# A change to a kernel

A Trainium2 kernel in raw Bass. Each change is traced through the code before it is run; then its result is given, and at the end why.

## The kernel

This version passes the check below. Parts that the changes do not touch are left out, as marked.

~~~python
from contextlib import ExitStack
import concourse.bass as bass
from concourse import mybir
F32 = mybir.dt.float32
F32R = mybir.dt.float32r
ALU = mybir.AluOpType
ACT = mybir.ActivationFunctionType
AX = mybir.AxisListType.X
P = 128
D = 256
KT = D // P
G = 4
W4 = G * P
H = 8
HD = D // H
HA = HD + 1
# ... lines 17 to 21 left out
HEAD_GROUPS = ((0, 3), (3, 3), (6, 2))
# ... lines 23 to 29 left out
def build(nc, x, adj, wq, bq, wk, bk, wv, bv, wo, bo, g1, b1, g2, b2, wf1, bf1, wf2, bf2,
          w1, as1, ad1, lg1, lb1, w2, as2, ad2, lg2, lb2, out):
    NG = x.shape[0]
    NC = NG // G
# ... lines 34 to 36 left out
    with ctx:
# ... lines 38 to 57 left out
        bo_bc, bf2_bc, c1_bc, c2_bc = (sb(n, [P, D]) for n in ("bo_bc", "bf2_bc", "c1_bc", "c2_bc"))
# ... lines 59 to 81 left out
        def overlay(base, limit):
            at = [base]
            def alloc(name, shape, dt=F32):
                t = nc.alloc_sbuf_tensor_at(name, shape, dt, offset=at[0])
# ... lines 86 to 88 left out
                at[0] += (n + 31) // 32 * 32
                assert at[0] <= limit, name
# ... lines 91 to 154 left out
        CA, CB, CC, CD = 0, NC, 2 * NC, 3 * NC
# ... lines 156 to 175 left out
        ln_st, ln_mv, ln_ve, ln_rs, ln_xn, ln_t, ln_xh, ln_xl = (
            sem(n) for n in ("ln_st", "ln_mv", "ln_ve", "ln_rs", "ln_xn", "ln_t", "ln_xh", "ln_xl"))
        ln_mr = sem("ln_mr")
        ln_nm = sem("ln_nm")
# ... lines 180 to 189 left out
        c_xb, d_xb = sem("c_xb"), sem("d_xb")
# ... lines 191 to 193 left out
        c_pp, c_o, c_ev, c_rec, c_att, c_x = (sem(n) for n in ("c_pp", "c_o", "c_ev", "c_rec", "c_att", "c_x"))
# ... lines 195 to 199 left out
        d_q, d_ft, d_fc, d_pp, d_o, d_rec, d_y = (sem(n) for n in ("d_q", "d_ft", "d_fc", "d_pp", "d_o", "d_rec", "d_y"))
        y_out = [sem("y_out0"), sem("y_out1")]
        C_START, Y_START = 1, 16
        EPS = {CA: eps_l0, CB: eps_l0, CC: eps_l1, CD: eps_l1}
        def nm_count(c, first):
            return c if first == CA else c - (CC - NC)
# ... lines 206 to 232 left out
        def _(dve):
            def stats(c, i, g):
                dve.bn_stats(st[:, g, :], xs(i, g)).then_inc(ln_st, 1)
            def aggr(c):
                for g in range(G):
                    dve.bn_aggr(mv[:, g, :], st[:, g, :]).then_inc(ln_mv, 1)
            def normalise(c, i, graphs=range(G)):
                dve.wait_ge(ln_rs, c + 1)
                wait_for(dve, ln_t, c * KT)
                for g in graphs:
                    dve.tensor_scalar(xn[:, g, :], xs(i, g), mv[:, g, 0:1], rstd[:, g:g + 1],
                                      ALU.subtract, ALU.mult).then_inc(ln_xn, 1)
# ... lines 245 to 248 left out
            def block_turn(c):
                dve.wait_ge(ln_xn, (c + 1) * G)
# ... lines 251 to 283 left out
            for g in range(G):
                stats(0, 0, g)
            dve.wait_ge(ln_st, G)
            aggr(0)
            setup_at["constants"] = steps[0]
            normalise(0, 0)
# ... lines 290 to 342 left out
            def setup_scores(layer):
# ... lines 344 to 349 left out
                if layer == 0:
                    for t in range(2):
                        for at, side, first_head in ((t, 0, 0), (66 + t, 0, 2), (64 + t, 1, 0), (2 + t, 1, 2)):
                            done(dve.tensor_scalar(wst[:, :, at:at + 33:32], wag[:, 0, side, :, 4 * t + first_head:4 * t + first_head + 2],
                                                   -0.8, None, ALU.mult))
                        for at, first_head in ((64 + t, 0), (2 + t, 2)):
                            heads = slice(4 * t + first_head, 4 * t + first_head + 2)
                            done(dve.tensor_tensor(wc[:, 0, :, at:at + 33:32], wa[:, 0, 0, :, heads], wa[:, 0, 1, :, heads], ALU.add))
                    for at in (8, 72):
                        done(dve.tensor_scalar(wst[:, :, at:at + H], wag[:, 0, 1], -1.0, None, ALU.mult))
# ... lines 360 to 375 left out
            def setup_constants():
# ... lines 377 to 382 left out
                done(dve.tensor_copy(c2_bc[:], F[0][:, D:2 * D]))
# ... lines 384 to 415 left out
            def a_stats(i, half, par, graphs):
# ... lines 417 to 424 left out
                for n in graphs:
                    stats(i + CA + 1, 0 if final else i + 1, n)
            def a_step(i, half, par):
                first, tail = (isinstance(i, int) and i == n for n in (0, NC))
                for pp in range(2):
# ... lines 430 to 459 left out
                    if pp == 0 and not tail:
                        a_stats(i, half, par, (2, 3))
                        dve.wait_ge(ln_st, (i + CA + 2) * G)
                    if back:
                        a_resid(*((i - 2, 2) if pp == 0 else (i - 1, 0)), s - 2)
                    if pp == 0 and not tail:
                        aggr(i + CA + 1)
# ... lines 467 to 474 left out
            def b_step(i, half, par):
                final = isinstance(i, int) and i == NC - 1
                c = CC if final else CB + 1 if i == 0 else i + CB + 2
                for f in range(FT):
                    if f == 1 and i != NC - 2:
                        dve.wait_ge(ln_st, (c + 1) * G)
                    if f == 6 and i == 0:
                        dve.wait_ge(ln_st, (CB + 3) * G)
                    dve.wait_ge(b_gh, i * FT + f + 1)
                    dve.tensor_tensor(gl[:, f, :], gf[f % 2][:], gh[:, f, :].bitcast(F32), ALU.subtract).then_inc(b_gl, 1)
                    if f == 0:
                        dve.wait_ge(*((b_x, G) if final else (a_x, (i + 2) * G)))
                        for g in range(G):
                            if i != NC - 2:
                                stats(c, c % NC, g)
                    if f == 1 and i != NC - 2:
                        aggr(c)
                    if final and f == 2:
                        setup_constants()
                    if f == 3 and (i == 0 or final):
                        normalise(c, c % NC)
                        if i == 0:
                            block_turn(c)
                    if f == 5 and i == 0:
                        for g in range(G):
                            stats(CB + 2, 2, g)
                    if f == 6 and i == 0:
                        aggr(CB + 2)
                    if final and f == 5:
                        dve.wait_ge(b_x, 3 * G)
                        dve.wait_ge(ln_mv, (CC + 1) * G)
                        for g in range(G):
                            stats(CC + 1, 1, g)
                    if final and f == 6:
                        dve.wait_ge(ln_st, (CC + 2) * G)
                        dve.wait_ge(ln_xn, (CC + 1) * G)
                        aggr(CC + 1)
                    if final and f == 7:
                        dve.wait_ge(ln_mv, (CC + 2) * G)
                        for g in range(G):
                            stats(CC + 2, 2, g)
                if final:
                    ln_lo(i + CB + 1)
                for g in range(G):
                    if g == 2 and not final:
                        turned_lo(i + CB + 1)
                        if i < NC - 2:
                            dve.wait_ge(ln_xl, (i + CB + 2) * KT)
                            normalise(i + CB + 2, i + 2)
# ... lines 524 to 556 left out
            def far_stats(i):
# ... lines 558 to 560 left out
                dve.wait_ge(ln_mv, c * G)
                if wraps:
                    dve.wait_ge(c_x, C_START + (nxt + 1) * G)
                for g in range(G):
                    stats(c, nxt, g)
# ... lines 566 to 575 left out
            def c_recip(i, par):
                dve.wait_ge(c_ev, i * len(HEAD_GROUPS) + len(HEAD_GROUPS))
                wait_for(dve, c_att, i * G + C_START)
# ... lines 579 to 595 left out
            def d_norms(i, half, par, first, last):
                if first == 0:
                    dve.wait_ge(y_out[par], half * 16 + Y_START)
                dve.wait_ge(d_o, i * G + last + 1)
                dve.reciprocal(crec[:, first:last + 1, 0:1], BK[:, 4 * par + first:4 * par + last + 1, D:D + 1]).then_inc(d_rec, 1)
                dve.wait_ge(d_rec, i * 3 + min(first, 2) + 1)
                for g in range(first, last + 1):
                    dve.wait_ge(d_xb, i * G + g + 1)
                    dve.scalar_tensor_tensor(out=y_sb[par][:, g, :], in0=BK[:, 4 * par + g, 0:D], scalar=crec[:, g, 0:1],
                                             in1=xs(i, g), op0=ALU.mult, op1=ALU.add).then_inc(d_y, 1)
            def d_lo(i, par, kt):
                dve.wait_ge(ln_xh, (i + CD) * KT + kt + 1)
                dve.tensor_tensor(xld[par][:, kt, :], ln_bank(i, par, kt), xhd[par][:, kt, :].bitcast(F32), ALU.subtract).then_inc(ln_xl, 1)
            def c1_step(i, half, par):
                back = not (isinstance(i, int) and i == 0)
                if back:
                    dve.wait_ge(c_bq, i)
                    hb_out(i - 1, 1 - par, 1)
                    c_scale(i - 1, 0)
                    c_scale(i - 1, 1)
                if back:
                    row_minima(i)
                if back:
                    c_scale(i - 1, 2)
                    c_scale(i - 1, 3)
                dve.wait_ge(ln_st, (i + CC + 3) * G)
                dve.wait_ge(ln_nm, nm_count(i + CC + 1, CC))
                if back:
                    row_shifts(i)
                aggr(i + CC + 2)
                if back and not (isinstance(i, int) and i == 1):
                    c_recip(i - 2, par)
                if back:
                    c_scale(i - 1, 4)
                    c_scale(i - 1, 5)
                if back:
                    row_limits(i, par)
                if back:
                    c_scale(i - 1, 6)
                    c_scale(i - 1, 7)
                lo_part(i + 1, 1 - par)
                dve.wait_ge(c_bq, i + 1)
                hb_out(i, par, 0)
                far_stats(i)
            chunks(dve, b_step)
            dve.wait_ge(b_x, NG)
            looped(dve, c1_step, tail=4)
            last = (NC - 1) % 2
# ... lines 644 to 654 stand in the diff
                back, old = at >= 1, at >= 2
# ... lines 656 to 675 stand in the diff
                if back:
                    d_norms(*prev, 0, 0)
                if more and at >= 1:
                    d_lo(i + 1, 1 - par, 0)
                if i == 0:
                    d_cap(i)
                if back:
                    d_norms(*prev, 1, 1)
                if more and at >= 1:
                    d_lo(i + 1, 1 - par, 1)
            chunks(dve, c2_step)
            d_cap(NC - 1)
            d_norms(NC - 2, NC // 2 - 1, 0, 2, 3)
            d_scale(NC - 1, 1)
            d_norms(NC - 1, NC // 2 - 1, 1, 0, 0)
            d_norms(NC - 1, NC // 2 - 1, 1, 1, 1)
            d_norms(NC - 1, NC // 2 - 1, 1, 2, 3)
        @block.sync
        def _(sp):
            def gate(sem, value):
                if isinstance(value, int) and value <= 0:
                    return
                sp.wait_ge(sem, value)
                sp.sem_inc(sp_gates, 1)
            def kp(w):
                return w.rearrange("(k p) n -> p k n", p=P)
            def load_adj(i, par):
                blocks = adj[bass.ds(i * G, G)].rearrange("g (r p) (c n) -> c p g r n", p=32, n=32)
                for c in range(4):
                    sp.dma_start(adj_in[par][c * 32:(c + 1) * 32].rearrange("p g (r n) -> p g r n", n=32),
                                 blocks[c]).then_inc(adj_ld[par], 16)
            def keep_adj(i, par):
                gate(adj_t, i + 1)
                sp.dma_start(adj_kept[bass.ds(i, 1)].rearrange("o p n -> p (o n)"), adj_tr[par][:]).then_inc(adj_st[par], 16)
            def load_a(i, half, par):
                gate(x_in[par], half * 16)
                sp.dma_start(x_all[:, bass.ds(i * G * D, G * D)].rearrange("p (g d) -> p g d", d=D),
                             x[bass.ds(i * G, G)].rearrange("g p d -> p g d")).then_inc(x_in[par], 16)
                gate(adj_t, i - 1)
                load_adj(i, par)
                if isinstance(i, int) and i == 0:
                    for w, name in ((wq, "wq"), (wk, "wk"), (wv, "wv")):
                        sp.dma_start(stage[name][:], kp(w)).then_inc(w_qkv, 16)
                    sp.dma_start(stage["wo"][:], kp(wo)).then_inc(w_out, 16)
                if isinstance(i, int) and i == 1:
                    sp.wait_ge(w_cols, 16 * len(first_cols))
                    for w, name in ((wf1, "wf1"), (wf2, "wf2")):
                        sp.dma_start(stage[name][:], kp(w)).then_inc(w_ff, 16)
            def a_step(i, half, par):
                if not (isinstance(i, int) and i == NC - 1):
                    load_a(i + 1, half + par, 1 - par)
# ... lines 727 to 769 left out
            sp.wait_ge(y_out[1], Y_START + 16 * (NC // 2))
        @block.gpsimd
        def _(pool):
            pool.sem_inc(c_att, C_START)
            pool.sem_inc(c_x, C_START)
            pool.memset(ident[:], 0.0).then_inc(s_ident, 1)
            pool.memset(neg_half[:], -0.5).then_inc(s_ident, 1)
            pool.memset(eps_l0[:], 1e-5).then_inc(s_ident, 1)
            pool.memset(eps_l1[:], 1e-6).then_inc(s_ident, 1)
            pool.memset(zero_g[:], 0.0).then_inc(s_ident, 1)
            pool.wait_ge(s_ident, 5)
            pool.affine_select(out=ident[:], in_=ident[:], compare_op=ALU.not_equal, fill=1.0, base=0,
                               pattern=[[-1, P]], channel_multiplier=1).then_inc(s_ident, 1)
            for r in range(2):
                pool.memset(v_sb[r][:], 1.0).then_inc(s_clear, 1)
            def add_bias(i, first, bias, signal):
                for g in range(G):
                    if first == CD and g == 2 and i > 1:
                        pool_cap(i - 1)
                    pool.wait_ge(ln_xn, (i + first) * G + G)
                    pool.tensor_tensor(xs(i, g), xs(i, g), bias[:], ALU.add).then_inc(signal, 1)
            def pool_cap(i):
                pool.wait_ge(d_ex, i * 3 + 1)
                pool.tensor_scalar(b_row[:], b_row[:], ROW_LIMIT, None, ALU.min).then_inc(d_cp, 1)
            def setup_gain(name, gain_at):
                w = stage[name]
                pool.wait_ge(w_late, 16 * (len(later_cols) + 2))
                pool.tensor_tensor(scaled[name][:], w[:],
                                   cols[:, gain_at:gain_at + KT].unsqueeze(2).to_broadcast([P, KT, w.shape[2]]),
                                   ALU.mult).then_inc(setup_pool, 1)
            def setup_lo(name, from_stage, hi_step):
                hi, lo = whl[name]
                n_out = stage[name].shape[2]
                pool.wait_ge(setup_act, hi_step)
                pool.tensor_tensor(lo[:, :, 0:n_out], (stage if from_stage else scaled)[name][:],
                                   hi[:, :, 0:n_out].bitcast(F32), ALU.subtract).then_inc(setup_pool, 1)
            def rstd_of(c, eps):
                pool.wait_ge(ln_mv, c * G + G)
                pool.tensor_tensor(ve[:], mv[:, :, 1], eps[:], ALU.add).then_inc(ln_ve, 1)
                pool.wait_ge(ln_ve, c + 1)
                pool.tensor_tensor(rstd[:], ve[:], neg_half[:], ALU.pow).then_inc(ln_rs, 1)
            def neg_mean_of(c, first):
                pool.wait_ge(ln_rs, c + 1)
                pool.tensor_tensor(ve[:], mv[:, :, 0], rstd[:], ALU.mult).then_inc(ln_mr, 1)
                pool.wait_ge(ln_mr, nm_count(c, first))
                pool.tensor_tensor(neg_mr[:], zero_g[:], ve[:], ALU.subtract).then_inc(ln_nm, 1)
                pool.wait_ge(ln_nm, nm_count(c, first))
            rstd_of(0, EPS[CA])
# ... lines 818 to 823 stand in the diff
                            residual_share(i - 2, par)
                    if first == CB:
                        add_bias(i, CB, bf2_bc, b_xb)
                    if first == CA and not (isinstance(i, int) and i == 0):
                        add_bias(i, CA, bo_bc, a_xb)
                    if first == CD:
                        add_bias(i, CD, c2_bc, d_xb)
                        if not (isinstance(i, int) and i >= NC - 2):
                            pool.wait_ge(ln_xn, (i + CD + 2) * G)
                            rstd_of(i + CD + 2, EPS[CD])
                            neg_mean_of(i + CD + 2, CD)
                    elif first == CC:
                        pool.wait_ge(ln_xn, (i + CC + 2) * G)
                        rstd_of(i + CC + 2, EPS[CC])
                        neg_mean_of(i + CC + 2, CC)
                    elif first == CB:
                        for c in ((CB + 1, CB + 2) if i == 0 else () if i == NC - 2 else (CC,) if i == NC - 1 else (i + CB + 2,)):
                            pool.wait_ge(ln_xn, c * G)
                            rstd_of(c, EPS[CC if c == CC else CB])
                    else:
                        pool.wait_ge(ln_xn, (i + first + 1) * G)
                        rstd_of(i + first + 1, EPS[first + NC] if final else EPS[first])
                        neg_mean_of(i + first + 1, first)
                    if first == CA and isinstance(i, int) and i == 0:
                        pool.wait_ge(w_ff, 32)
                        setup_gain("wf1", 10)
                        pool.wait_ge(setup_dve, setup_at["biases"])
                        add_bias(0, CA, bo_bc, a_xb)
                    if first == CA and isinstance(i, int) and i == 1:
                        setup_lo("wf1", False, 1)
                        setup_lo("wf2", True, 2)
                    if first == CB and isinstance(i, int) and i == 0:
                        pool.wait_ge(w_l1, 16 * 6)
                        setup_gain("w1", 24)
                        setup_gain("w2", 28)
                    if first == CB and isinstance(i, int) and i == 1:
                        setup_lo("w1", False, 3)
                        setup_lo("w2", False, 4)
                    if first == CC and not (isinstance(i, int) and i < 2):
                        residual_sum(i - 2)
                def residual_share(i, par):
                    for g in range(G):
                        pool.wait_ge(c_rec, i + 1)
                        wait_for(pool, c_x, i * G + C_START)
                        pool.tensor_tensor(atc[:, g, :].rearrange("p (h d) -> p h d", d=HD),
                                           o_sb[par][:, g, :].rearrange("p (h c) -> p h c", c=HA)[:, :, 0:HD],
                                           crec[:, g, :].unsqueeze(2).to_broadcast([P, H, HD]), ALU.mult).then_inc(c_att, 1)
                def residual_sum(i):
                    for g in range(G):
                        pool.wait_ge(c_xb, i * G + g + 1)
                        pool.wait_ge(c_att, i * G + g + 1 + C_START)
                        pool.tensor_tensor(xs(i, g), atc[:, g, :], xs(i, g), ALU.add).then_inc(c_x, 1)
                if first == CB:
                    pool.wait_ge(a_x, NG)
                    pool.memset(sd[:], 0.0).then_inc(d_clear, 1)
                    for r in range(2):
                        pool.memset(hc[r][:, :, D:D + 1], 1.0).then_inc(d_clear, 1)
                if first == CC:
                    pool.wait_ge(setup_dve, setup_at["all"])
                    pool.wait_ge(ln_xn, (CC + 1) * G)
                    rstd_of(CC + 1, EPS[CC])
                    neg_mean_of(CC + 1, CC)
                (looped if first == CC else chunks)(pool, norms)
# ... lines 887 to 892 stand in the diff
        def _(act):
            def load_columns(vectors, signal):
                for vec, at in vectors:
                    n = vec.shape[0] // P
                    with nc.allow_non_contiguous_dma("a vector as columns"):
                        act.dma_start(cols[:, at:at + n], vec.rearrange("(k p) -> p k", p=P)).then_inc(signal, 16)
            load_columns(first_cols, w_cols)
            for dst, r in ((bo_bc, bo), (bf2_bc, bf2)):
                act.dma_start(dst[:], r.partition_broadcast(P)).then_inc(w_late, 16)
            load_columns(later_cols, w_late)
            def setup_hi(name, from_stage, after_pool):
                act.wait_ge(setup_pool, after_pool)
                act.wait_ge(w_ff, 32)
                act.activation(whl[name][0][:, :, 0:stage[name].shape[2]], (stage if from_stage else scaled)[name][:],
                               ACT.Copy).then_inc(setup_act, 1)
            def ln_hi(c):
                for kt in range(KT):
                    act.wait_ge(ln_t, c * KT + kt + 1)
                    act.activation(xh[:, kt, :], F[kt][:], ACT.Copy).then_inc(ln_xh, 1)
            def turned_hi(c):
                act.wait_ge(ln_ld, (c - CB) * 256)
                for kt in range(KT):
                    act.activation(by_graph(xh[:, kt, :]), turned_rows(kt), ACT.Copy).then_inc(ln_xh, 1)
            def a_adj(i, par):
                act.wait_ge(adj_t, i + 1)
                act.activation(ft_sb[par][:].rearrange("p g n -> p (g n)"), adj_tr[par][:], ACT.Exp,
                               bias=exp_bias[:, 0:1], scale=2.0).then_inc(a_et, 1)
            def a_qk_out(i, par, n):
                dst = (q_sb, k_sb)[n // 2][par][:, n % 2, :]
                act.wait_ge(a_qk, i * 4 + n + 1)
                act.activation(dst, F[(n + 1) % 2][:], ACT.Identity, bias=bcol[:, n:n + 1],
                               scale=LOGIT_SCALE if n < 2 else 1.0).then_inc(a_qkev, 1)
            def a_v_out(i, par, n):
                act.wait_ge(a_v, i * 2 + n + 1)
                for e in range(2):
                    r = act.activation(v_sb[par][:, (2 * n + e) * H * HA:(2 * n + e + 1) * H * HA].rearrange("p (h c) -> p h c", c=HA)[:, :, 0:HD],
                                       F[1 - n][:, e * D:(e + 1) * D].rearrange("p (h c) -> p h c", c=HD), ACT.Copy)
                r.then_inc(a_vev, 1)
            def a_exps(sp, r):
                if r % 2 == 0:
                    act.wait_ge(a_nm, sp * 2 + (r // 2 + 1))
                for q in range(4):
                    j = 4 * r + q
                    e = act.activation(e_sb[:, j, :], LE[:, r, q, :], ACT.Exp, bias=nmx[:, j:j + 1], scale=1.0)
                e.then_inc(a_e, 1)
            def a_att_copy(s):
                act.wait_ge(a_at, s + 1)
                wait_for(act, a_wo, s)
                act.activation(att_t[:], AT_ps, ACT.Copy).then_inc(a_ac, 1)
            def normalise(i, first, graphs):
                if isinstance(i, int) and i == NC - 1:
                    if first == CD:
                        return
                    nxt = 0
                else:
                    nxt = i + 1
                c = i + first + 1
                act.wait_ge(ln_nm, nm_count(c, first))
                act.wait_ge(ln_t, c * KT)
                for g in graphs:
                    act.activation(xn[:, g, :], xs(nxt, g), ACT.Identity, scale=rstd[:, g:g + 1],
                                   bias=neg_mr[:, g:g + 1]).then_inc(ln_xn, 1)
            def a_step(i, half, par):
                first, tail = (isinstance(i, int) and i == n for n in (0, NC))
                for pp in range(2):
# ... lines 958 to 975 left out
                    if pp == 1 and not tail:
                        normalise(i, CA, (0, 1))
# ... lines 978 to 992 left out
                    if not tail:
                        if pp == 0:
                            a_qk_out(i, par, 2)
                        else:
                            normalise(i, CA, (2, 3))
# ... lines 998 to 1006 left out
            def b_step(i, half, par):
# ... lines 1008 to 1023 left out
                if isinstance(i, int) and i == NC - 1:
                    act.activation(warm[:], zero_g[:], ACT.Exp)
                    normalise(0, CC, range(G))
# ... lines 1027 to 1032 left out
            def c1_step(i, half, par):
                back = not (isinstance(i, int) and i == 0)
                if back:
                    normalise(i, CC, range(G))
                    far_minima(i)
                if back and not (isinstance(i, int) and i == 1):
                    c_out_copy(i - 2, par, 1)
                    c_out_copy(i - 2, par, 2)
# ... lines 1041 to 1046 left out
                if back:
                    c_out_copy(i - 1, 1 - par, 0)
# ... lines 1049 to 1061 left out
                act.wait_ge(r_sh, i + 1)
                wait_for(act, r_c, i)
                for g in range(G):
                    r = act.activation(row_e[:, g * P:(g + 1) * P], ROWS_PS[:, g * P:(g + 1) * P], ACT.Exp, bias=row_sh[:, g:g + 1],
                                       scale=row_sign[:, 0:1])
                r.then_inc(r_e, 1)
            def inverse_rows(i, par, t):
                act.wait_ge(r_c, i + 1)
                wait_for(act, r_q, i * 2 - 1 + t)
                for to, of in ((0, 64), (64, 0)):
                    r = act.activation(inv[t][to:to + 64, :], row_c[par][of:of + 64, :], ACT.Copy, scale=half_row[of:of + 64, t:t + 1])
                r.then_inc(r_inv[t], 1)
            def d_hi(i, par, kt):
                act.wait_ge(ln_t, (i + CD) * KT + kt + 1)
                act.activation(xhd[par][:, kt, :], ln_bank(i, par, kt), ACT.Copy).then_inc(ln_xh, 1)
            def d_h_out(i, par, g):
                act.wait_ge(d_h, i * G + g + 1)
                act.activation(hc[par][:, g, 0:D], BK[:, 4 * par + g, 0:D], ACT.Copy).then_inc(d_hc, 1)
            def d_columns(i, par, n):
                act.wait_ge(d_h, i * G + 2 * n + 2)
                act.activation(sd[:, :, 64 * n:64 * n + 64:32],
                               BK[:, 4 * par + 2 * n:4 * par + 2 * n + 2, D:D + 2].rearrange("p g k -> p k g"), ACT.Copy).then_inc(d_sd, 1)
            def d_exps(i, par):
                for n, (dst, at, scale) in enumerate(((b_row, 0, 0.8), (e_row, P, 1.0), (f_row, P, 0.2))):
                    act.wait_ge(d_tb, i + 1)
                    wait_for(act, d_ft, i)
                    act.activation(dst[:], T_ps[par][:, at:at + P], ACT.Exp, bias=turn_bias[:, n:n + 1], scale=scale).then_inc(d_ex, 1)
            def d_f_out(i, par):
                act.wait_ge(d_ft, i + 1)
                wait_for(act, d_pp, i * G)
                act.activation(f_col[:], FC_ps[par], ACT.Copy).then_inc(d_fc, 1)
            def bq_out(i, par):
                act.wait_ge(r_t, i + 1)
                wait_for(act, c_o, (i - 1) * H)
                row = ROWS_PS[:].rearrange("p (g c) -> p g c", c=P)[:, :, 8:8 + H]
                act.activation(bq_sb[par][:], row, ACT.Copy).then_inc(c_bq, 1)
                act.activation(hb_view(par)[:, :, :, HD], row, ACT.Copy).then_inc(c_one, 1)
            def c_out_copy(i, par, k):
                first, heads = HEAD_GROUPS[k]
                if k == 0:
                    wait_for(act, c_att, (i - 1) * G + C_START)
                act.wait_ge(c_o, i * H + first + heads)
                act.activation(o_sb[par][:, :, first * HA:(first + heads) * HA],
                               BK[:, 4 + (par + k) % 2, 0:G * heads * HA].rearrange("p (g c) -> p g c", g=G), ACT.Copy).then_inc(c_ev, 1)
            act.activation(warm[:], zero_g[:], ACT.Gelu)
            act.wait_ge(a_x, NG)
            for r in range(2):
                act.wait_ge(adj_st[r], NC // 2 * 16)
# ... lines 1110 to 1121 stand in the diff
            def c2_step(i, half, par):
                back = not (isinstance(i, int) and i == 0)
                more = back and not (isinstance(i, int) and i == NC - 1)
                if back:
                    normalise(i, CD, (0, 1))
                d_h_out(i, par, 0)
                if back:
                    normalise(i, CD, (2,))
                d_h_out(i, par, 1)
                d_columns(i, par, 0)
                if back:
                    d_f_out(i - 1, 1 - par)
                    normalise(i, CD, (3,))
                d_h_out(i, par, 2)
                d_columns(i, par, 1)
                d_h_out(i, par, 3)
                if more:
                    d_hi(i + 1, 1 - par, 0)
                    d_hi(i + 1, 1 - par, 1)
                d_exps(i, par)
            chunks(act, c2_step)
            d_f_out(NC - 1, 1)
        @block.tensor
        def _(pe):
            def three(dst, w_hi, w_lo, m_hi, m_lo, start, stop):
                pe.matmul(dst, w_hi, m_hi, start=start, stop=False)
                pe.matmul(dst, w_hi, m_lo, start=False, stop=False)
                return pe.matmul(dst, w_lo, m_hi, start=False, stop=stop)
            def wide(dst, name, at):
                hi, lo = whl[name]
                for kt in range(KT):
                    r = three(dst, hi[:, kt, at:at + P], lo[:, kt, at:at + P], xh[:, kt, :], xl[:, kt, :], kt == 0, kt == KT - 1)
                return r
            def tall(dst, name, g, start, par=0):
                hi, lo = whl[name]
                for kt in range(KT):
                    n = slice(g * P, (g + 1) * P)
                    pe.matmul(dst, xhd[par][:, kt, n], hi[:, kt, :], start=start and kt == 0, stop=False, skip_group_check=True)
                    pe.matmul(dst, xld[par][:, kt, n], hi[:, kt, :], start=False, stop=False, skip_group_check=True)
                    r = pe.matmul(dst, xhd[par][:, kt, n], lo[:, kt, :], start=False, stop=(kt == KT - 1), skip_group_check=True)
                return r
            def ln_turn(c, banks=F):
                pe.wait_ge(ln_xn, c * G + G)
                for kt in range(KT):
                    for g in range(G):
                        r = pe.transpose(banks[kt][:, g * P:(g + 1) * P], xn[:, g, kt * P:(kt + 1) * P], ident[:])
                    r.then_inc(ln_t, 1)
            def bias_column(dst, w, m, b_at):
# ... lines 1170 to 1228 left out
            def a_av(s, sp, i, par, pp, g):
# ... lines 1230 to 1232 left out
                for h in range(H):
                    j, at = 4 * (h % 4) + 2 * g + h // 4, ((2 * pp + g) * H + h) * HA
                    for c in range(4):
                        rows = slice(c * HD, (c + 1) * HD)
                        m = pe.matmul(O_ps[rows, h, :], pt_sb[pp][:, j, rows], v_sb[par][:, at:at + HA],
# ... lines 1238 to 1347 left out
            def d_ln_turn(i, par, kt):
                pe.wait_ge(ln_xn, (i + CD) * G + G)
                pe.wait_ge(ln_xl, (i + CD) * KT)
# ... lines 1351 to 1364 left out
            def ratios(i, par, t):
                pe.wait_ge(r_inv[t], i + 1)
                wait_for(pe, c_pp, i * H + 4 * t)
                for g in range(G):
                    n = slice(g * P, (g + 1) * P)
                    for r in range(4):
                        rows = slice(r * 32, r * 32 + 4)
                        m = pe.matmul(BK[:, r, n], inv[t][rows, n], row_c[par][rows, n], start=True, stop=True, tile_position=(r * 32, 0))
                m.then_inc(r_q, 1)
            def c_av(i, par, h):
                k = h // 3
                first, heads = HEAD_GROUPS[k]
                pe.wait_ge(c_pp, i * H + h + 1)
                if h == 0:
                    pe.wait_ge(c_hb, i * 2 + 2)
                    pe.wait_ge(c_one, i + 1)
                if h == first:
                    wait_for(pe, c_ev, i * len(HEAD_GROUPS) + (k - 1))
                for g in range(G):
                    at = (g * heads + h - first) * HA
                    for c in range(4):
                        rows = slice(c * HD, (c + 1) * HD)
                        r = pe.matmul(BK[rows, 4 + (par + k) % 2, at:at + HA], pp[h][:, g, rows],
                                      hb[par][:, (g * H + h) * HA:(g * H + h + 1) * HA],
                                      start=True, stop=True, tile_position=(0, c * HD))
                r.then_inc(c_o, 1)
            def c_h_out(g, par):
                r = tall(F[g // 2][:, (g % 2) * D:(g % 2 + 1) * D], "w1", g, g % 2 == 0, par)
                if g % 2 == 1:
                    r.then_inc(c_h, 1)
            def c1_step(i, half, par):
                back = not (isinstance(i, int) and i == 0)
                far = back and not (isinstance(i, int) and i == 1)
                if back:
                    pe.wait_ge(ln_xl, (i + CC) * KT + 2)
                    ratios(i - 1, 1 - par, 0)
                    pe.wait_ge(c_hb, i * 2)
                    c_st(i, 0, par)
                    c_st(i, 1, par)
                if far:
                    for h in range(4, H):
                        c_av(i - 2, par, h)
                if back:
                    ratios(i - 1, 1 - par, 1)
                c_h_out(0, par)
                c_h_out(1, par)
                if back:
                    c1_turn(i + 1)
                else:
                    pe.wait_ge(b_x, NG)
                row_turn(i, par)
                if back:
                    for h in range(4):
                        c_av(i - 1, 1 - par, h)
                pe.wait_ge(c_one, i + 1)
                c_h_out(2, par)
                c_h_out(3, par)
            pe.wait_ge(a_x, NG)
            pe.wait_ge(setup_act, 2)
            pe.wait_ge(setup_pool, 3)
            chunks(pe, b_step)
            pe.wait_ge(setup_act, 4)
# ... lines 1427 to 1443 stand in the diff
                dst, n = BK[:, 4 * par + g, 0:D + 2], slice(g * P, (g + 1) * P)
                pe.wait_ge(ln_xh, (i + CD) * KT + KT)
                wait_for(pe, d_y, (i - 2) * G + (g + 1))
                for kt in range(KT):
                    pe.matmul(dst, xhd[par][:, kt, n], hi[:, kt, :], start=(kt == 0), stop=False)
                    pe.matmul(dst, xhd[par][:, kt, n], lo[:, kt, :], start=False, stop=False)
            def d_h_lo(i, par, g):
                hi = whl["w2"][0]
                dst, n = BK[:, 4 * par + g, 0:D + 2], slice(g * P, (g + 1) * P)
                for kt in range(KT):
                    pe.wait_ge(ln_xl, (i + CD) * KT + kt + 1)
                    r = pe.matmul(dst, xld[par][:, kt, n], hi[:, kt, :], start=False, stop=(kt == KT - 1))
                r.then_inc(d_h, 1)
            def d_h_pair(i, par, g):
                d_h_hi(i, par, g)
                d_h_hi(i, par, g + 1)
                d_h_lo(i, par, g)
                d_h_lo(i, par, g + 1)
            def d_turn(i, par):
                pe.wait_ge(d_sd, i * 2 + 2)
                pe.wait_ge(d_hc, i * G + 3)
                for k in range(2):
                    r = pe.transpose(T_ps[par][:, k * P:(k + 1) * P], sd[:, k, :], ident[:])
                r.then_inc(d_t, 1)
            def d_outer(i, par):
                pe.wait_ge(d_cp, i + 1)
                pe.wait_ge(d_ex, i * 3 + 3)
                pe.wait_ge(d_hc, i * G + G)
                if not (isinstance(i, int) and i == NC - 1):
                    pe.wait_ge(ln_xl, (i + CD + 1) * KT + KT)
                for g in range(G):
                    row = slice(g * 32, g * 32 + 1)
                    r = pe.matmul(BK[:, 4 * par + g, 0:P], e_row[row, :], b_row[row, :], start=True, stop=True, tile_position=(g * 32, 0))
                r.then_inc(d_q, 1)
                pe.matmul(FC_ps[par], f_row[:], ident[:, 0:P:32], start=True, stop=True).then_inc(d_ft, 1)
            def d_av(i, par, g):
                pe.wait_ge(d_pp, i * G + g + 1)
                pe.matmul(BK[:, 4 * par + g, 0:D + 1], pp[0][:, g, :], hc[par][:, g, :], start=True, stop=True).then_inc(d_o, 1)
# ... lines 1482 to 1487 stand in the diff
                d_h_pair(i, par, 2)
                if back:
                    d_av(i - 1, 1 - par, 0)
                d_turn(i, par)
                if more:
                    d_ln_turn(i + 1, 1 - par, 0)
                    d_ln_turn(i + 1, 1 - par, 1)
                if back:
# ... lines 1496 to 1502 stand in the diff
            for g in range(G):
                d_av(NC - 1, last, g)
_INS = ['x', 'adj', 'L0_gnn_Wq', 'L0_gnn_bq', 'L0_gnn_Wk', 'L0_gnn_bk', 'L0_gnn_Wv', 'L0_gnn_bv', 'L0_gnn_Wo', 'L0_gnn_bo',
        'L0_gnn_g1', 'L0_gnn_b1', 'L0_gnn_g2', 'L0_gnn_b2', 'L0_gnn_Wf1', 'L0_gnn_bf1', 'L0_gnn_Wf2', 'L0_gnn_bf2',
        'L1_gnn_W1', 'L1_gnn_a_src1', 'L1_gnn_a_dst1', 'L1_gnn_g1', 'L1_gnn_b1',
        'L1_gnn_W2', 'L1_gnn_a_src2', 'L1_gnn_a_dst2', 'L1_gnn_g2', 'L1_gnn_b2']
def kernel(**inputs):
    import numpy as _np
    import concourse.bacc as _bacc
    from concourse import mybir as _mybir
    from concourse.bass_utils import run_bass_kernel_spmd as _run
    nc = _bacc.Bacc("TRN2", target_bir_lowering=False, num_devices=1)
    arrays, args = {}, []
    for name in _INS:
        a = _np.ascontiguousarray(inputs[name])
        arrays[f"in_{name}_dram"] = a
        args.append(nc.dram_tensor(f"in_{name}_dram", a.shape, _mybir.dt.from_np(a.dtype), kind="ExternalInput").ap())
    args.append(nc.dram_tensor("out_0_dram", inputs["x"].shape, _mybir.dt.float32, kind="ExternalOutput").ap())
    build(nc, *args)
    r = _run(nc, [arrays], core_ids=[0])
    return r.results[0]["out_0_dram"]
~~~

## The check

Each version is built for the chip and then run in the instruction-level simulator with its race detector on. The run must end, and the outputs must be finite and agree with the reference within bounds. A version can fail by a data race, a semaphore race, a deadlock, NaN or inf, wrong values, a read of memory that it has not written, or a refusal by the build. The simulator fills memory that was never written with NaN and refuses most reads of bytes that still belong to an earlier tile.

## Change 1, to the kernel above

~~~diff
--- before.py
+++ after.py
@@ -644,11 +644,17 @@
             hb_out(NC - 1, last, 1)
             for h in range(4):
                 c_scale(NC - 1, h)
+            dve.wait_ge(ln_nm, nm_count(CD + 1, CD))
+            dve.wait_ge(ln_st, (CD + 3) * G)
+            aggr(CD + 2)
             c_recip(NC - 2, 1 - last)
             for h in range(4, H):
                 c_scale(NC - 1, h)
             d_lo(1, 1, 0)
             d_lo(1, 1, 1)
+            dve.wait_ge(ln_mv, (CD + 3) * G)
+            for g in range(G):
+                stats(CD + 3, 3, g)
             c_recip(NC - 1, last)
             def c2_step(i, half, par):
                 at = i if isinstance(i, int) else 2
@@ -656,20 +662,20 @@
                 more, ahead, far = (not (isinstance(i, int) and i >= NC - n) for n in (1, 2, 3))
                 older = (i - 2, half - 1, par)
                 prev = (i - 1, half - (1 - par), 1 - par)
-                if ahead:
+                if ahead and i > 0:
                     dve.wait_ge(ln_nm, nm_count(i + CD + 1, CD))
                     dve.wait_ge(ln_st, (i + CD + 3) * G)
                 if old:
                     d_norms(*older, 2, 3)
-                if ahead:
+                if ahead and i > 0:
                     aggr(i + CD + 2)
-                if far:
+                if far and i > 0:
                     dve.wait_ge(ln_mv, (i + CD + 3) * G)
                     stats(i + CD + 3, i + 3, 0)
                     stats(i + CD + 3, i + 3, 1)
                 if back:
                     d_scale(i - 1, 1 - par)
-                if far:
+                if far and i > 0:
                     stats(i + CD + 3, i + 3, 2)
                     stats(i + CD + 3, i + 3, 3)
                 d_bias(i, par)
@@ -818,6 +824,8 @@
             for first, last in ((CA, NC - 1), (CB, NC - 1), (CC, NC - 1), (CD, NC - 1)):
                 def norms(i, half, par, first=first):
                     final = isinstance(i, int) and i == NC - 1
+                    if first == CD and i == 0:
+                        return
                     if first == CC:
                         add_bias(i, CC, c1_bc, c_xb)
                         if not (isinstance(i, int) and i < 2):
@@ -887,6 +895,10 @@
                 if first == CC:
                     residual_share(NC - 2, NC % 2)
                     residual_sum(NC - 2)
+                    add_bias(0, CD, c2_bc, d_xb)
+                    pool.wait_ge(ln_xn, (CD + 2) * G)
+                    rstd_of(CD + 2, EPS[CD])
+                    neg_mean_of(CD + 2, CD)
                     residual_share(NC - 1, (NC - 1) % 2)
                     residual_sum(NC - 1)
         @block.scalar
@@ -1110,12 +1122,12 @@
             chunks(act, b_step)
             looped(act, c1_step)
             last = (NC - 1) % 2
+            normalise(0, CD, range(G))
             c_out_copy(NC - 2, 1 - last, 1)
             c_out_copy(NC - 2, 1 - last, 2)
-            normalise(0, CD, range(G))
-            c_out_copy(NC - 1, last, 0)
             d_hi(1, 1, 0)
             d_hi(1, 1, 1)
+            c_out_copy(NC - 1, last, 0)
             c_out_copy(NC - 1, last, 1)
             c_out_copy(NC - 1, last, 2)
             act.wait_ge(d_clear, 3)
@@ -1427,17 +1439,15 @@
             pe.wait_ge(setup_pool, 7)
             looped(pe, c1_step)
             last = (NC - 1) % 2
+            for h in range(4, H):
+                c_av(NC - 2, 1 - last, h)
             pe.wait_ge(ln_xl, (CD + 1) * KT)
             ratios(NC - 1, last, 0)
-            for h in range(4, H):
-                c_av(NC - 2, 1 - last, h)
-            ratios(NC - 1, last, 1)
-            for h in range(4):
-                c_av(NC - 1, last, h)
             pe.wait_ge(c_hb, NC * 2)
             d_ln_turn(1, 1, 0)
             d_ln_turn(1, 1, 1)
-            for h in range(4, H):
+            ratios(NC - 1, last, 1)
+            for h in range(H):
                 c_av(NC - 1, last, h)
             def d_h_hi(i, par, g):
                 hi, lo = whl["w2"]
@@ -1482,6 +1492,8 @@
             def c2_step(i, half, par):
                 back = not (isinstance(i, int) and i == 0)
                 more = back and not (isinstance(i, int) and i == NC - 1)
+                if i == 1:
+                    pe.wait_ge(c_ev, NC * len(HEAD_GROUPS))
                 d_h_pair(i, par, 0)
                 if back:
                     d_outer(i - 1, 1 - par)
@@ -1496,7 +1508,6 @@
                     for g in range(1, G):
                         d_av(i - 1, 1 - par, g)
             pe.wait_ge(c_pp, NC * H)
-            pe.wait_ge(c_ev, NC * len(HEAD_GROUPS))
             pe.wait_ge(d_clear, 3)
             chunks(pe, c2_step)
             d_outer(NC - 1, last)
~~~

### Trace

**Step 1. The diff, hunk by hunk.**
- DVE tail: `aggr(CD + 2)` and `stats(CD + 3, 3, g)`, with their waits, move out of `c2_step(0)`. They touch `mv`, `st`, `xs(3)`, `ln_mv`, `ln_st`.
- - DVE `c2_step`: the four blocks gain `i > 0`.
- Pool `norms`: returns for `first == CD and i == 0`.
- Pool tail: bias of chunk 0, `rstd_of(CD + 2)` and `neg_mean_of(CD + 2, CD)` go between `residual_sum(NC - 2)` and `residual_share(NC - 1, ...)`. They touch `xs(0)`, `ve`, `rstd`, `neg_mr`, `d_xb`, `ln_ve`, `ln_rs`, `ln_mr`, `ln_nm`.
- ACT tail: `normalise(0, CD, ...)` moves before the NC-2 copies, and `d_hi(1, 1, kt)` before `c_out_copy(NC - 1, last, 0)`.
- PE tail: `c_av(NC - 2, 4..7)` comes first, `d_ln_turn(1, 1, kt)` moves before `ratios(NC - 1, last, 1)`, and all `c_av(NC - 1, h)` come last.
- PE `c2_step`: the wait `c_ev >= 3*NC` moves from before step 0 to the top of step 1.

**Step 2. `mv` and `st` on DVE.** Could `aggr(CD + 2)` overwrite `mv` under a reader? `far_stats(NC-1)` does statistics c = CD+2, by the wait pattern in `c1_step`, so `ln_st` reaches (CD+3)*G. The mv of CD+1 is read by `rstd_of(CD+1)` and `neg_mean_of(CD+1)`. Both run in Pool `norms(NC-1)` of CC, and DVE waits for `nm_count(CD + 1, CD)`. ACT reads only `rstd` and `neg_mr`. `stats(CD+3)` rewrites `st` after `ln_mv >= (CD+3)*G`, so the aggregation has finished reading. Both hazards have their waits.

**Step 3. `xs(3)` in the early stats.** Is the layer residual of chunk 3 finished? `c_recip(NC - 2, ...)` precedes and waits `c_att >= (NC-2)*G + 1`. That needs `residual_share(NC-3)`, which waits `c_x >= (NC-3)*G + 1`, so chunks 0 to NC-4 are summed. Chunk 3 is included when NC is at least 7. NC comes from `x.shape[0]`, which is not printed. The old place had one more chunk of margin, so only NC = 6 among even counts would change, a small residual doubt.

**Step 4. Continuity of counts in step 1.** DVE `c2_step(1)` waits `ln_nm` for CD+2 (Pool tail), `ln_st >= (CD+4)*G` (the new stats), then does `aggr(CD+3)`, waits `ln_mv >= (CD+4)*G` and does stats CD+4. No index is skipped or repeated. Pool `norms(1)` does `rstd_of(CD+3)`, and its `ln_ve` wait of CD+4 follows the tail's CD+3.

**Step 5. Pool tail.** `add_bias(0, CD, ...)` waits `ln_xn >= (CD+1)*G`, so ACT's normalisation of `xs(0)` has completed. `i > 1` is false, so no `pool_cap`. Then `ln_xn >= (CD+2)*G` proves that ACT has read `rstd` and `neg_mr` for CD+1 before both are overwritten. `rstd_of(CD+2)` needs `ln_mv >= (CD+3)*G`, given by DVE before `c_recip(NC-2)`. `ve` was last read by the subtraction of CD+1, whose `ln_nm` Pool waited for. The Pool-to-Pool hand-offs inside the helpers keep semaphore waits. `d_xb` still counts chunk 0 first.

**Step 6. Does the new order make a cycle?**
- PE: `c_av(NC-2, 4..7)` needs `c_pp` up to (NC-1)*H, given by `c_scale(NC-2, ...)` in DVE's last loop trip. At h = 6 it needs `c_ev >= 3*(NC-2)+1`, from the k=0 copy in ACT's last trip.
- PE: `ratios(NC-1, last, 0)` needs the inverse rows. ACT's tail prints no such call, so it lies in omitted step lines. Its `r_q` thresholds, 2i-1 and 2i, involve only chunk NC-2.
- PE: `c_hb >= 2*NC` comes from the first call of the DVE tail.
- PE: `d_ln_turn` needs `ln_xn >= (CD+2)*G`, from ACT's first tail action. That needs `ln_nm` of CD+1 and `ln_t >= (CD+1)*KT`, produced by the last loop trip.
- PE: `ratios(..., 1)` needs `c_pp >= (NC-1)*H+4`; DVE does these four scales before its new waits.
- DVE: `c_recip(NC-2)` needs the ACT copies, which need only PE's first tail block. Scales 4 to 7 follow, then `d_lo` needs `d_hi`, whose transposes PE has already issued.
- PE: `c_av(NC-1, 6)` needs `c_ev >= 3*(NC-1)+1`. ACT gives it after `d_hi`, using `c_o` from h = 0..2, already issued.
- Pool: share(NC-2) needs `c_recip(NC-2)`. Share(NC-1) needs `c_recip(NC-1)`, which needs only share(NC-2) and all copies.

Every edge points to earlier work, so no cycle appears.

**Step 7. Banks of the early LN turn.** Which banks does `ln_bank(1, 1, kt)` occupy? Its definition is left out. In the old order banks 0 to 3 held unread ratios, and banks 4 and 5 held attention output, with the h = 3 part of a group open, when `d_ln_turn` ran. That leaves 6 and 7 if PSUM's eight banks are `BK`. `c_hb >= 2*NC` still stands before it and covers the last evacuation of the h output. The removed `c_one` wait of `c_av(NC-1, 0)` is repeated inside `c1_step`, before `c_h_out(2, par)`. `xhd[1]` is read by c1 matmuls earlier in PE order. The Trainium skill, on TensorE, says matmuls complete in program order, so `ln_t` covers those reads.

**Step 8. Attention banks 4 and 5.** NC is even and last = 1. NC-2 has k=1 in bank 5 and k=2 in bank 4. NC-1 has k=0 in 5, k=1 in 4, k=2 in 5. The waits are `c_ev` 3*(NC-1)-1, 3*(NC-1) and 3*(NC-1)+1, each naming the copy that last used that bank. `pp[4..7]` are rewritten by scales of NC-1, while their readers now come first on PE.

**Step 9. The moved `c_ev` wait.** Does PE step 0 write bank 4 or 5 while ACT copies? `d_h_pair(0, 0, ...)` writes `BK[:, g, 0:258]`, banks 0 to 3, after `c_pp >= NC*H`, so DVE's ratio reads are over. `back` and `more` are false, so there is no outer product and no LN turn. `d_turn(0, 0)` writes `T_ps[0]`, whose definition is left out. It waits `d_hc >= 3`, which suits a bank of its own half. Moreover ACT issues `d_h_out(0, ...)` only after all its attention copies, and DVE's column bias comes later. ACT is strict FIFO, and PE's `d_sd`/`d_hc` waits attach to ACT instructions after those copies, so even a bank 4 or 5 placement would follow them. Step 1 then waits for all copies before writing bank 4.

**Step 10. Conditions.** `i > 0` and `i == 1` need integer trips. These steps come through `chunks`, whose other body compares `i < NC - 2` unguarded. In the Pool hunk `first == CD` short-circuits for the looped CC. No new operand form appears.

**Step 11. Weighing.** No race, cycle or count mismatch is found. The riskiest new access is the LN transpose into `ln_bank(1, 1, kt)` ahead of the second ratios; `pe.wait_ge(c_hb, NC * 2)` closes it as far as the printed lines show. Next is PE step 0 without the `c_ev` wait, closed by `c_pp` and by the wait at `i == 1`. The forecast is a pass, with the omitted bank map and the size of NC as the remaining doubt.

Verdict before the run: it passes the check (chance of passing: 87 in 100).

### Result

The version failed with a data race.

~~~text
RaceCondition: Single-core race (core 0)
WRITE(crec_131) without proper synchronization with prior op READ(crec_131) which is Pool instruction #510, but this WRITE is only synchronized with Pool instructions through #509.
Prior Instruction I-5377 :  PL TensorTensor wait:S[c_x]>=61 out=[dt.float32@atc_120_set:[[1024, 128], [1, 256]]] in=[dt.float32@o_sb1_109_set:[[1056, 128], [33, 8], [1, 32]], dt.float32@crec_131_set:[[32, 128], [1, 8], [0, 32]]] op=AluOpType.mult  update:S[c_att]++1
Current Instruction I-3178 : DVE Reciprocal wait:S[d_o]>=1 out=[dt.float32@crec_131_set:[[32, 128], [1, 1]]] in=[dt.float32@BK_set+256:[[4096, 128], [1, 1]]]  update:S[d_rec]++1
~~~

## Trying a fix

The prior operation is a Pool multiply in `residual_share`; its `c_x>=61` equals `i * G + C_START` for i = 15, so it reads `crec` for the last chunk, NC = 16. The current operation is the reciprocal of `d_norms` for chunk 0, g = 0, which waits only `d_o>=1`. Formerly Pool ran `neg_mean_of(CD + 2, CD)` after `residual_share(NC - 1, ...)`, so the `ln_nm` wait in DVE step 1 covered those reads. The change moved it ahead, likely Pool #509, leaving #510 uncovered. A repair can make DVE wait for Pool's final share. `c_x` at `NC * G + C_START` covers the last sum as well, hence also its `atc` reads. Placing the wait beside that `ln_nm` wait restores the whole lost order, also before `y_sb` is written, and leaves the early Pool work in place.

~~~diff
--- before.py
+++ after.py
@@ -665,4 +665,6 @@
                 if ahead and i > 0:
                     dve.wait_ge(ln_nm, nm_count(i + CD + 1, CD))
+                    if isinstance(i, int) and i == 1:
+                        dve.wait_ge(c_x, NC * G + C_START)
                     dve.wait_ge(ln_st, (i + CD + 3) * G)
                 if old:
~~~

`c_x` reaches 65 only after every share and sum of the tail, so the `crec` writes of step 1 and later follow the reads. Pool reaches 65 from `c_recip(NC - 1, last)`, which DVE has already issued, so no cycle forms. The remaining risk is another hazard that the first report hid: ACT or PE work that leaned on the old `ln_nm` or `c_ev` order, perhaps through memory placed by an omitted overlay. Chance of passing: 81 in 100.

The patched version passed the check.

The run confirms that the added `c_x` wait closes the race; the patched version was not run on a chip. It orders more than `crec` needs: DVE's `aggr` and stats of step 1 now follow the last sum. `c_att` at `NC * G + C_START`, just before `d_norms(*prev, 0, 0)`, looks sufficient for `crec` by the code; whether `y_sb` or other memory needs the last sum as well rests on the left-out placement lines. Two phrases are too wide. "waits only `d_o>=1`": `y_out` is waited for too. "restores the whole lost order": on DVE alone, not on ACT.

## Why change 1 failed

Of the incrementing engine's own work, an unchanged wait covers only what that engine placed before the increment. In the passing kernel Pool ran `neg_mean_of(CD + 2, CD)` in `norms(0)`, behind all shares, and that order alone protected `crec`. The `d_xb` wait in `d_norms` stands after the reciprocal, and no printed `d_o` path passes through the last share.

On a chip (not run) the engines are unsynchronised except by semaphores, as the Trainium skill's overview states. A late Pool could read chunk 15's factors overwritten and give wrong values.

The trace in hindsight. Step 5 went wrong by omission. It checked `ve`, `rstd`, `neg_mr` and `xs(0)` for the moved Pool block, but not what the block's old place behind `residual_share(NC - 1, ...)` had been ordering.

Step 4 quoted the very wait, "`ln_nm` for CD+2 (Pool tail)", and tested only that counts were continuous. It assumed that a wait with an unchanged value keeps its meaning. Step 6 ended at "Share(NC-1) needs `c_recip(NC-1)`" and never asked who writes `crec` next.

`d_norms` prints that writer: `dve.reciprocal(crec[:, first:last + 1, 0:1], ...)`, behind `y_out` and `d_o`. Listing its waits against Pool's new order would have shown that none follows the last share. `d_cp` does not help at step 1: `pool_cap` starts at `i > 1`, and DVE itself does `d_cap(i)` for `i == 0`.

Step 11's "No race, cycle or count mismatch is found" missed the race. Step 3's doubt about NC = 6 is void, since NC is 16.

To carry over. When an instruction that increments a semaphore moves ahead of other work on its engine, list every wait on that semaphore and every buffer that the passed-over work reads or writes. For each such buffer, here `crec`, find the next writer on another engine, and the next reader where the passed-over work writes the buffer, and a wait that still covers the access.
